# A change to a kernel

A Trainium2 kernel in raw Bass. Each change is traced through the code before it is run; then its result is given, and at the end why.

## The inputs

From the reference program:

~~~python
kernel_name = 'mk_xattn_ffn_d1_seqx_r4_ca4cc9'
~~~

The reference program's inputs, by name, type and shape:

~~~text
x: float32 [2, 512, 256]
ctx_1024: float32 [2, 1024, 256]
L0_xattn_W_Q: float32 [256, 256]
L0_xattn_b_Q: float32 [256]
L0_xattn_W_K: float32 [256, 256]
L0_xattn_b_K: float32 [256]
L0_xattn_W_V: float32 [256, 256]
L0_xattn_b_V: float32 [256]
L0_xattn_W_O: float32 [256, 256]
L0_xattn_b_O: float32 [256]
L0_ffn_router_w: float32 [8, 256]
L0_ffn_router_bias: float32 [8]
L0_ffn_sw1: float32 [256, 512]
L0_ffn_sw3: float32 [256, 512]
L0_ffn_sw2: float32 [512, 256]
L0_ffn_ew1: float32 [8, 256, 256]
L0_ffn_ew2: float32 [8, 256, 256]
~~~

## The kernel

This version passes the check below. Parts that the changes do not touch are left out, as marked.

~~~python
from contextlib import ExitStack
import concourse.bass as bass
from concourse import mybir
F32 = mybir.dt.float32
F32R = mybir.dt.float32r
BF16 = mybir.dt.bfloat16
ALU = mybir.AluOpType
ACT = mybir.ActivationFunctionType
AX = mybir.AxisListType
P = 128
B, S, T, D = 2, 512, 1024, 256
NH, DK = 16, 16
NE, HS = 8, 512
N = 512
KT = D // P
GH = 4
NG = B * NH // GH
HG = NH // GH
QT = S // P
KP = T // P // 2
UG = GH * KP
NU = NG * UG
LEAD = 20
TERMS = 6
KROWS = TERMS * DK
EPS = 1e-5
SLOTS = 3
# ... lines 28 to 34 stand in the diff
            ("K", 0, 1, 0), ("K", 0, 1, 1), ("Q", 0, 1, 0)] + [("V", 0, i, 0) for i in range(4)]
    jobs += [("T", 1, 0, 0), ("T", 1, 1, 0)]
# ... lines 37 to 39 left out
    NJ = len(jobs)
    kq_jobs = [j for j in jobs if j[0] in "KQ"]
    kq_of = {j: c for c, j in enumerate(kq_jobs)}
    def job_frees(i, upto):
        return sum(1 for n in range(upto) if n % 4 == i)
    def around_unit(n):
# ... lines 46 to 71 left out
        if n == 6 * UG + 8:
            todo += [("xpose2", 0)]
# ... lines 74 to 87 stand in the diff
            steps.append(("unit", n))
        steps += around_unit(n)
    pairs = [(tb, k) for tb in range(2) for k in range(4 + NE)]
    steps += [("h", 0), ("h", 1), ("sums", NG - 1), ("norm", NG - 1), ("h", 2), ("h", 3), ("oproj", 1)]
    for p in range(4, len(pairs)):
        tb, k = pairs[p]
# ... lines 94 to 100 left out
        elif k > 4:
            steps.append(("y", tb * (NE + 1) + k - 4))
# ... lines 103 to 115 stand in the diff
    def entry_of_pair(p):
        tb, k = pairs[p]
        return tb * (4 + 2 * NE) + (k if k < 4 else 4 + 2 * (k - 4))
    NSW = 6
# ... lines 120 to 122 left out
    EARLY = NSW + EW
# ... lines 124 to 128 left out
    with ExitStack() as ctx:
        def sb(name, shape, dt):
            return ctx.enter_context(nc.sbuf_tensor(name, shape, dt))
        def sem(name):
# ... lines 133 to 140 stand in the diff
        WH = sb("WH", [P, 10, N], F32R)
        XT = sb("XT", [P, 8, N], F32R)
        PB = sb("PB", [P, PR, 2 * N], F32)
        VA = sb("VA", [P, B, 8, NH, DK + 1], F32)
        QS = [sb(f"QS{i}", [P, GH, S], BF16) for i in range(SLOTS)]
# ... lines 146 to 158 stand in the diff
        stats = sb("stats", [P, 8, 6], F32)
        mv = sb("mv", [P, 8, 2], F32)
        ve = sb("ve", [P, 8], F32)
        lnv = sb("lnv", [P, 8], F32)
        rstd0 = sb("rstd0", [P, 8], F32)
# ... lines 164 to 171 stand in the diff
        desc = sb("desc", [P, NE], F32)
        comb = sb("comb", [P, 8, NE], F32)
        sums16 = sb("sums16", [P, GH * N // P], F32)
        rsum16 = sb("rsum16", [P, GH * N // P], F32)
        xn = KS[2][:, :, :].bitcast(F32).rearrange("p a b -> p (a b)").rearrange("p (t d) -> p t d", d=D)
        craw = PB[:, 0:4, :].rearrange("p a b -> p (a b)").rearrange("p (k t) -> p k t", k=KT)
        wraw = PB[:, 4:6, :].rearrange("p a b -> p (a b)").rearrange("p (w k n) -> p w k n", w=4, k=KT)
        woraw = PB[:, 6, :].rearrange("p (g n) -> p g n", g=HG)
# ... lines 180 to 185 left out
        xt_hl = [XT[:, 4 * i:4 * i + 4, :].rearrange("p (k b) n -> p k b n", b=2) for i in range(2)]
# ... lines 187 to 194 left out
        ks_d = nc.dram_tensor("ks_d", (B, 2, 3, 2, DK, GH, T), BF16, kind="Internal").ap()
        ld_x = sem("ld_x")
# ... lines 197 to 204 stand in the diff
        acc_zero = sem("acc_zero")
# ... lines 206 to 212 left out
        pool_split = sem("pool_split")
        pool_chain = sem("pool_chain")
        jobs_done = sem("jobs_done")
        job_free = [sem(f"job_free{i}") for i in range(4)]
        xt_hi = sem("xt_hi")
        kq_hi = sem("kq_hi")
        kq_mid = sem("kq_mid")
        kq_split = sem("kq_split")
        kq_stored = [sem(f"kq_stored{c}") for c in range(len(kq_jobs))]
        stk_loaded = [sem(f"stk_loaded{i}") for i in range(SLOTS)]
        bias_loaded = [sem(f"bias_loaded{i}") for i in range(2)]
        ring_full = sem("ring_full")
        ring_empty = sem("ring_empty")
        negm_ready = sem("negm_ready")
        scores_done = sem("scores_done")
        exp_done = sem("exp_done")
        pv_done = sem("pv_done")
        u_ready = sem("u_ready")
# ... lines 231 to 235 left out
        t2_hi = sem("t2_hi")
        rt_logits = sem("rt_logits")
        su_loaded = sem("su_loaded")
        su_recip = sem("su_recip")
        ru_loaded = sem("ru_loaded")
        ru_zero = sem("ru_zero")
        bvw_added = sem("bvw_added")
        rt_exp = sem("rt_exp")
        h_full = sem("h_full")
# ... lines 245 to 254 stand in the diff
        def _(sp):
            cT = ctxT.rearrange("(k p) t -> p k t", p=P)
            sp.dma_start(wraw[:, WK], wkT.rearrange("(k p) n -> p k n", p=P)).then_inc(ld_w[WK], 16)
            for tb in range(2):
                sp.dma_start(craw[:, :, tb * N:(tb + 1) * N], cT[:, :, tb * N:(tb + 1) * N]).then_inc(ld_ctx[tb], 16)
            sp.dma_start(x_sb[:, :, :], x.rearrange("(t p) d -> p t d", p=P)).then_inc(ld_x, 16)
            sp.dma_start(wraw[:, WQ], wqT.rearrange("(k p) n -> p k n", p=P)).then_inc(ld_w[WQ], 16)
            sp.dma_start(wraw[:, WV], wvT.rearrange("(k p) n -> p k n", p=P)).then_inc(ld_w[WV], 16)
            sp.dma_start(craw[:, :, T:], cT[:, :, T:]).then_inc(ld_ctx[2], 16)
            def load_stack(g):
                b, hg, s = g // HG, g % HG, g % SLOTS
                if hg % 2 == 0:
                    for c in range(kq_count(b, hg // 2), kq_count(b, hg // 2) + 3):
                        sp.wait_ge(kq_stored[c], 16)
# ... lines 269 to 275 stand in the diff
                    sp.dma_start(QS[s][rows, :, :].rearrange("r j t -> r (j t)"),
                                 qs_d[b, hg // 2, 3 - n:4 - n, hg % 2].rearrange("o d j t -> o d (j t)")
                                 .broadcast_to([n, DK, GH * S])).then_inc(stk_loaded[s], 16)
# ... lines 279 to 282 left out
            def load_bias(g):
                sp.wait_ge(ring_empty, ring_at[("negmax", g)] + 1)
                for c in range(2):
                    sp.dma_start(QS[g % SLOTS][KROWS + c:KROWS + c + 1, :, :],
                                 nrow[GH * c:GH * c + GH, g % 2, :]).then_inc(bias_loaded[g % 2], 16)
            def load_chunk(c):
                if c >= 2:
                    sp.wait_ge(w_split, c - 1)
                dst = RAW[:, c % 2, :]
                if c >= 4:
                    dst = dst.rearrange("p (k n) -> p k n", k=2)
                sp.dma_start(dst, chunk_src(c)).then_inc(wraw_loaded[c % 2], 16)
# ... lines 295 to 310 stand in the diff
                if g + SLOTS < NG:
                    load_stack(g + SLOTS)
                sp.wait_ge(u_ready, g + 1)
# ... lines 314 to 323 stand in the diff
        @block.gpsimd
        def _(pool):
            k = 0
# ... lines 327 to 334 stand in the diff
            pool.wait_ge(const_step, 3)
# ... lines 336 to 341 left out
            pool.wait_ge(consts, 1 + NE + 3)
# ... lines 343 to 358 stand in the diff
            pool.memset(KS[2][KROWS:KROWS + 2, :, :], 1.0).then_inc(ones2, 1)
            pool.wait_ge(ones2, 1)
            pool.wait_ge(xn_ready, 8)
            pool.wait_ge(bvw_added, 1)
            for t in range(8):
                pool.tensor_tensor(x_sb[:, t, :], x_sb[:, t, :], bo_sb[:, :], ALU.add).then_inc(bo_added, 1)
            def split_chunk(c):
                pool.wait_ge(wraw_loaded[c % 2], 16 * (c // 2 + 1))
                if c < NSW:
                    hi, lo = SWH[:, c, 0:N], SWH[:, c, N:]
                else:
                    s = (c - NSW) % EW
                    hi, lo = R1[:, s, 0:N], R1[:, s, N:]
                    if c == NSW:
# ... lines 373 to 385 stand in the diff
                split_chunk(c)
        @block.scalar
        def _(act):
            chain = [0]
            def link(ins):
# ... lines 391 to 407 stand in the diff
                act.activation(rstd0[:, :], lnv[:, :], ACT.Exp, scale=-0.5).then_inc(rstd_guess, 1)
            def split_high(i):
                it = splits[i]
                if it[0] == "w":
                    act.wait_ge(ld_w[it[1]], 16)
                    act.activation(w_hl[it[1]][0], wraw[:, it[1]], ACT.Copy).then_inc(split_hi, 1)
# ... lines 414 to 417 left out
            def job(n):
                kind, b, m, tb = jobs[n]
                if kind == "T":
                    act.wait_ge(jobs_done, n + 1)
                    act.activation(xt_hl[0][:, m, b, :], bank[n % 4][:, :], ACT.Copy).then_inc(xt_hi, 1)
                if kind == "V":
                    act.wait_ge(jobs_done, n + 1)
                    act.activation(VA[:, b, 2 * m:2 * m + 2, :, 0:DK],
                                   bank[n % 4].rearrange("p (t h d) -> p t h d", t=2, h=NH), ACT.Copy)\
                       .then_inc(job_free[n % 4], 1)
                if kind in "KQ":
# ... lines 429 to 452 stand in the diff
                if p == 0:
                    act.wait_ge(pv_done, 2 * (NU // 4 - 1))
# ... lines 455 to 461 left out
            for st in steps:
# ... lines 463 to 471 left out
                elif st[0] == "evac":
# ... lines 473 to 476 left out
                    else:
                        act.wait_ge(kq_split, len(kq_jobs))
                        act.wait_ge(acc_zero, 1)
                    act.activation(U, acc, ACT.Copy).then_inc(u_ready, 1)
                elif st[0] == "norm":
                    g = st[1]
                    act.wait_ge(ring_empty, ring_at[("sums", g)] + 1)
# ... lines 484 to 501 stand in the diff
                    act.activation(rt[:, 1, 4 * b:4 * b + 4], rt[:, 0, 4 * b:4 * b + 4], ACT.Exp, scale=-1.0)\
# ... lines 503 to 506 left out
        def _(dve):
            chain = [0]
            def link(ins):
# ... lines 510 to 516 stand in the diff
                link(last)
                for t in tiles:
                    last = dve.bn_aggr(mv[:, t, :], stats[:, t, :])
                link(last)
                dve.tensor_scalar(ve[:, :], mv[:, :, 1], EPS, None, ALU.add).then_inc(var_ready, 1)
# ... lines 522 to 540 left out
            def job(n):
                kind, b, m, tb = jobs[n]
                if kind == "T":
                    i = 2 * b + m
                    dve.wait_ge(xt_hi, i + 1)
                    dve.tensor_tensor(xt_hl[1][:, m, b, :], bank[n % 4][:, :], raw(xt_hl[0][:, m, b, :]), ALU.subtract)\
                        .then_inc(job_free[n % 4], 1)
                if kind in "KQ":
# ... lines 549 to 559 stand in the diff
                b = st[1]
                ts = slice(4 * b, 4 * b + 4)
                (lg, e_, s_, sel_, eq, w_, oh, oh2, both, prod) = (rt[:, i, ts] for i in range(10))
# ... lines 563 to 577 stand in the diff
                rbv = rb_sb[:, :].rearrange("p (o e) -> p o e", o=1)
# ... lines 579 to 602 left out
            def hidden(p):
                tb, k = pairs[p]
                for i in range(1 if k < 4 else 2):
# ... lines 606 to 609 left out
                    if k < 4:
# ... lines 611 to 648 stand in the diff
            def xt_low(i, b, src):
# ... lines 650 to 657 stand in the diff
                    dve.wait_ge(ld_x, 16)
# ... lines 659 to 663 left out
                        normalise(t)
# ... lines 665 to 697 stand in the diff
                elif st[0] == "recip":
# ... lines 699 to 701 left out
                    dve.reciprocal(rsum16[:, :], sums16[:, :]).then_inc(su_recip, 1)
# ... lines 703 to 714 stand in the diff
                    add_y(st[1])
        @block.tensor
        def _(pe):
# ... lines 718 to 721 left out
            def job(n):
                kind, b, m, tb = jobs[n]
                o = bank[n % 4]
# ... lines 725 to 732 stand in the diff
                elif kind == "T":
# ... lines 734 to 751 left out
                else:
                    pe.wait_ge(split_lo, 5 if b == 0 else 7)
                    for t in range(2):
                        c0 = b * T + (2 * m + t) * P
                        for kt in range(KT):
# ... lines 757 to 770 stand in the diff
                elif st[0] == "unit":
# ... lines 772 to 775 left out
                    if r == 0:
                        pe.wait_ge(bias_loaded[g % 2], 32 * (g // 2 + 1))
# ... lines 778 to 811 stand in the diff
                                         nhl[:, g % 2, qt].rearrange("p c j -> p (c j)"), identb[:, :],
                                         start=True, stop=True)
                    last.then_inc(ring_full, 1)
                elif st[0] == "pv":
# ... lines 816 to 822 stand in the diff
                            else:
                                pe.wait_ge(acc_zero, 1)
                    b, hg = g // HG, g % HG
                    for j in range(GH):
                        last = pe.matmul(acc[32 * j:32 * j + DK + 1, :], VA[:, b, 2 * kp + kk, GH * hg + j, :],
                                         PB[:, (4 * q + j) % PR, kk * N:(kk + 1) * N],
                                         start=(kp == 0 and kk == 0), stop=(kp == KP - 1 and kk == 1))
# ... lines 830 to 885 stand in the diff
                        else:
# ... lines 887 to 898 left out
                    r.then_inc(h_full, 1)
# ... lines 900 to 912 stand in the diff
                            else:
                                w, c0 = R1[:, (2 * (tb * NE + k - 1) + 1) % EW, :], i * D
# ... lines 915 to 921 stand in the diff
    return sum(1 for i in range(p + 1) if i % 2 == p % 2 and pairs[i][1] < 4)
_OUTS = [((1024, 256), 'float32')]
def kernel(**inputs):
# ... lines 925 to 928 left out
    nc = _bacc.Bacc("TRN2", target_bir_lowering=False, num_devices=1)
# ... lines 930 to 943 stand in the diff
    arrays, args = {}, []
    for name, v in data.items():
        v = _np.ascontiguousarray(v)
        arrays[f"in_{name}_dram"] = v
        args.append(nc.dram_tensor(f"in_{name}_dram", v.shape, _mybir.dt.from_np(v.dtype), kind="ExternalInput").ap())
    args.append(nc.dram_tensor("out_0_dram", (B * S, D), F32, kind="ExternalOutput").ap())
# ... lines 950 to 952 left out
~~~

## The check

Each version is built for the chip and then run in the instruction-level simulator with its race detector on. The run must end, and the outputs must be finite and agree with the reference within bounds. A version can fail by a data race, a semaphore race, a deadlock, NaN or inf, wrong values, a read of memory that it has not written, or a refusal by the build. The simulator fills memory that was never written with NaN and refuses most reads of bytes that still belong to an earlier tile. The race detector takes semaphore waits and drains, with what follows from them, as order. Queue order serves between TensorE's matmuls and transposes, except in the row-tile case below; on another engine it does not order a compute instruction's write after an earlier compute instruction's read, whatever the distance. It also counts as data races, when nothing orders them, two engines on one PSUM bank and 32-partition quadrant, reads included; two matmuls from different row tiles of one tiling mode into one bank and quadrant; and two Pool instructions in which different Q7 cores both read or both write the same 16 partitions, the cores being counted from each operand's start partition. A wait on an engine's compute instruction covers its earlier compute instructions. Most reads of SBUF or PSUM bytes last written under another tensor's name are refused, padding included.

## Change 1, to the kernel above

~~~diff
--- before.py
+++ after.py
@@ -28,7 +28,7 @@
 PR = 8
 HR = 7
 EW = 6
-def xattn_ffn(nc, x, ctxT, bqkT, wqT, wkT, wvT, bvT, woT, bo, rwT, rbias, sw1, sw3, sw2, ew1, ew2, out):
+def xattn_ffn(nc, x, ctxT, wqT, wkT, wvT, woP, smalls, bias_rows, sw1, sw3, sw2, ew1, ew2, out):
     splits = [("w", 0), ("c", 0, 0), ("c", 0, 1), ("w", 1), ("w", 2), ("c", 1, 0), ("c", 1, 1)]
     NSP = len(splits)
     jobs = [("K", 0, 0, 0), ("K", 0, 0, 1), ("T", 0, 0, 0), ("T", 0, 1, 0), ("Q", 0, 0, 0),
@@ -74,14 +74,19 @@
         if n == 6 * UG + 13:
             todo += [("router", 0)]
         return todo
-    steps = [("split", i) for i in range(3)] + [("stats", 0), ("split", 3), ("job", 0), ("job", 1), ("norm1", 0)]
-    steps += [("job", 2), ("job", 3), ("job", 4), ("split", 4), ("job", 5), ("norm1", 1), ("split", 5), ("split", 6)]
+    steps = [("split", i) for i in range(3)] + [("stats", 0), ("job", 0), ("job", 1), ("mid", 0), ("norm1", 0)]
+    steps += [("split", 3), ("mid", 1), ("job", 2), ("job", 3), ("mid", 2), ("mid", 3), ("job", 4), ("split", 4)]
+    steps += [("job", 5), ("mid", 4), ("norm1", 1), ("job", 6), ("mid", 5), ("split", 5), ("job", 7), ("mid", 6)]
+    steps += [("split", 6), ("mid", 7)]
     m = 0
-    for n in range(6, NJ):
+    for n in range(8, NJ):
         steps.append(("job", n))
-        if n >= 11:
-            for m in range(2 * (n - 11), min(2 * (n - 11) + 2, UG)):
-                steps.append(("max", m))
+        if m < UG and n >= 9:
+            steps.append(("max", m))
+            m += 1
+        if n > 8:
+            steps.append(("mid", n - 1))
+    steps += [("mid", NJ - 1), ("clear",)] + [("max", i) for i in range(m, UG)]
     steps += [("negmax", 0)] + [("max", m) for m in range(UG, LEAD)]
     for n in range(NU + 6):
         if n < NU:
@@ -103,13 +108,10 @@
         elif k == 0:
             steps.append(("y", tb * (NE + 1) - 1))
     steps.append(("y", 2 * (NE + 1) - 1))
-    ring_at, NR, turn_at = {}, 0, {}
+    ring_at = {}
     for st in steps:
-        if st[0] in ("max", "negmax", "sums", "oproj") or st in (("xpose2", 0), ("router", 0)):
-            ring_at[st] = NR
-            NR += 2 if st[0] in ("max", "oproj", "xpose2") else 1
-        elif st[0] in ("y", "xpose2", "router"):
-            turn_at[st] = len(turn_at)
+        if st[0] in ("max", "negmax", "sums", "oproj", "xpose2", "router", "y"):
+            ring_at[st] = len(ring_at)
     def y_of_entry(i):
         tb, k = i // (4 + 2 * NE), i % (4 + 2 * NE)
         return tb * (NE + 1) + (0 if k < 4 else 1 + (k - 4) // 2)
@@ -133,8 +135,7 @@
             return ctx.enter_context(nc.semaphore(name))
         psum = ctx.enter_context(nc.psum_tensor("psum", [P, 8, N], F32))
         bank = [psum[:, i, :] for i in range(8)]
-        ring = bank[4:7]
-        acc = bank[7]
+        acc = bank[3]
         x_sb = sb("x_sb", [P, 8, D], F32)
         R1 = sb("R1", [P, 8, 1024], F32R)
         SWH = sb("SWH", [P, NSW, 1024], F32R)
@@ -146,13 +147,13 @@
         KS = [sb(f"KS{i}", [P, GH, T], BF16) for i in range(SLOTS)]
         RAW = sb("RAW", [P, 2, N], F32)
         TMP = sb("TMP", [P, 4, N], F32)
-        PARTS = sb("PARTS", [P, 2, 3, N], BF16)
-        bv_sb = sb("bv_sb", [P, HG], F32)
-        bo_sb = sb("bo_sb", [P, D], F32)
-        bqk = sb("bqk", [P, 4], F32)
-        rw_raw = sb("rw_raw", [P, KT, NE], F32)
+        PARTS = sb("PARTS", [P, 3, 3, N], BF16)
+        small = sb("small", [P, 4 + HG + KT * NE], F32)
+        bqk, bv_sb = small[:, 0:4], small[:, 4:4 + HG]
+        rw_raw = small[:, 4 + HG:].rearrange("p (k e) -> p k e", k=KT)
+        rows = sb("rows", [P, D + NE], F32)
+        bo_sb, rb_sb = rows[:, 0:D], rows[:, D:]
         rw = sb("rw", [P, 2, KT, NE], F32R)
-        rb_sb = sb("rb_sb", [P, NE], F32)
         ident = sb("ident", [P, P], F32)
         identb = sb("identb", [P, P], BF16)
         sel = sb("sel", [P, P], F32)
@@ -164,8 +165,7 @@
         nt1 = sb("nt1", [P, 8], F32)
         nt2 = sb("nt2", [P, 8], F32)
         rstd = sb("rstd", [P, 8], F32)
-        mx = sb("mx", [P, 2, GH, QT, 2], F32)
-        negm = sb("negm", [P, GH, QT], F32)
+        negm = sb("negm", [P, 2, GH, QT], F32)
         nhl = sb("nhl", [P, 2, QT, 2, GH], BF16)
         one8 = sb("one8", [P, 4 * NE], F32)
         rs = sb("rs", [P, 8, 8], F32)
@@ -197,8 +197,8 @@
         ld_ctx = [sem(f"ld_ctx{i}") for i in range(3)]
         ld_w = [sem(f"ld_w{w}") for w in range(3)]
         ld_wo = sem("ld_wo")
-        ld_bias = sem("ld_bias")
-        ld_rw = sem("ld_rw")
+        ld_small = sem("ld_small")
+        ld_rows = sem("ld_rows")
         consts = sem("consts")
         const_step = sem("const_step")
         ones2 = sem("ones2")
@@ -245,10 +245,10 @@
         h_free = [sem(f"h_free{i}") for i in range(2)]
         g_ready = sem("g_ready")
         ht_ready = sem("ht_ready")
-        turn_full = sem("turn_full")
-        turn_free = sem("turn_free")
         stored = sem("stored")
         block = ctx.enter_context(nc.Block())
+        def ring_bank(st, i=0):
+            return bank[4 + 2 * (ring_at[st] % 2) + i]
         def kq_count(b, m):
             return 3 * (2 * b + m)
         @block.sync
@@ -269,7 +269,7 @@
                 if g == 2:
                     sp.wait_ge(jobs_done, jobs.index(("T", 1, 1, 0)) + 1)
                 if g >= SLOTS:
-                    sp.wait_ge(scores_done, UG * (g - SLOTS + 1))
+                    sp.wait_ge(scores_done, 2 * UG * (g - SLOTS + 1))
                 row = 0
                 for n in (3, 2, 1):
                     rows = slice(row, row + n * DK)
@@ -295,16 +295,15 @@
             for c, (kind, b, m, tb) in enumerate(kq_jobs):
                 sp.wait_ge(kq_split, c + 1)
                 dst = qs_d[b, m] if kind == "Q" else ks_d[b, m, :, :, :, :, tb * N:(tb + 1) * N]
-                sp.dma_start(dst.rearrange("p l d j t -> (l d j) p t"), PARTS[:, c % 2, :, :])\
+                sp.dma_start(dst.rearrange("p l d j t -> (l d j) p t"), PARTS[:, c % 3, :, :])\
                     .then_inc(kq_stored[c], 16)
                 if c == 2:
                     load_stack(0)
+                if c == 4:
                     load_stack(1)
-                if c == 5:
+                if c == 8:
                     load_stack(2)
             load_bias(0)
-            for c in range(EARLY):
-                load_chunk(c)
             for g in range(NG):
                 if g + 1 < NG:
                     load_bias(g + 1)
@@ -314,10 +313,12 @@
                 sp.dma_start(sums16[:, :], U[DK::32, :]).then_inc(su_loaded, 16)
                 sp.wait_ge(su_recip, g + 1)
                 sp.dma_start(RU[DK::32, :], rsum16[:, :]).then_inc(ru_loaded, 16)
+                for c in range(2 * g, min(2 * g + 2, EARLY)):
+                    load_chunk(c)
             for c in range(EARLY, NCH):
                 load_chunk(c)
             for tb in range(2):
-                sp.wait_ge(turn_free, turn_at[("y", (tb + 1) * (NE + 1) - 1)] + 1)
+                sp.wait_ge(ring_empty, ring_at[("y", (tb + 1) * (NE + 1) - 1)] + 1)
                 sp.dma_start(out.rearrange("(t p) d -> p t d", p=P)[:, 4 * tb:4 * tb + 4, :],
                              x_sb[:, 4 * tb:4 * tb + 4, :]).then_inc(stored, 16)
             sp.wait_ge(stored, 32)
@@ -327,8 +328,6 @@
             for t in (ident, identb, sel):
                 pool.memset(t[:, :], 0.0).then_inc(const_step, 1)
             pool.memset(RU, 0.0).then_inc(ru_zero, 1)
-            pool.memset(bv_sb[:, :], 0.0).then_inc(ru_zero, 1)
-            pool.memset(woraw, 0.0).then_inc(const_step, 1)
             pool.memset(VA[:, :, :, :, DK:DK + 1], 1.0).then_inc(consts, 1)
             for e in range(NE):
                 pool.memset(desc[:, e:e + 1], float(NE - e)).then_inc(consts, 1)
@@ -343,16 +342,16 @@
             for s in range(2):
                 pool.memset(KS[s][KROWS:KROWS + 2, :, :], 1.0).then_inc(consts, 1)
                 pool.wait_ge(consts, 1 + NE + 3 + s + 1)
-            pool.wait_ge(ld_rw, 32)
-            pool.tensor_scalar(rw[:, 0], rw_raw[:, :, :], 1.0, 1.0, ALU.mult, ALU.mult).then_inc(pool_chain, 1)
-            pool.wait_ge(ld_wo, 16 * GH)
+            pool.wait_ge(ld_small, 16)
+            pool.tensor_scalar(rw[:, 0], rw_raw, 1.0, 1.0, ALU.mult, ALU.mult).then_inc(pool_chain, 1)
+            pool.wait_ge(ld_wo, 16)
             pool.tensor_scalar(wo_hl[0], woraw, 1.0, 1.0, ALU.mult, ALU.mult).then_inc(pool_chain, 1)
             pool.wait_ge(pool_chain, 2)
-            pool.tensor_tensor(rw[:, 1], rw_raw[:, :, :], raw(rw[:, 0]), ALU.subtract).then_inc(pool_split, 1)
+            pool.tensor_tensor(rw[:, 1], rw_raw, raw(rw[:, 0]), ALU.subtract).then_inc(pool_split, 1)
             pool.tensor_tensor(wo_hl[1], woraw, raw(wo_hl[0]), ALU.subtract).then_inc(pool_split, 1)
             for c in range(len(kq_jobs)):
                 pool.wait_ge(kq_mid, c + 1)
-                pool.tensor_tensor(PARTS[:, c % 2, 2, :], TMP[:, c % 2, :], PARTS[:, c % 2, 1, :], ALU.subtract)\
+                pool.tensor_tensor(PARTS[:, c % 3, 2, :], TMP[:, c % 3, :], PARTS[:, c % 3, 1, :], ALU.subtract)\
                     .then_inc(kq_split, 1)
             pool.wait_ge(jobs_done, jobs.index(("T", 1, 1, 0)) + 1)
             pool.wait_ge(kq_split, len(kq_jobs))
@@ -373,13 +372,13 @@
                         pool.wait_ge(jobs_done, NJ)
                     if c >= EARLY:
                         q = (c - EARLY) // 2
-                        pool.wait_ge(turn_full, turn_at[("y", q // NE * (NE + 1) + 1 + q % NE)] + 1)
+                        pool.wait_ge(ring_full, ring_at[("y", q // NE * (NE + 1) + 1 + q % NE)] + 1)
                 pool.tensor_scalar(hi, RAW[:, c % 2, :], 1.0, 1.0, ALU.mult, ALU.mult).then_inc(pool_chain, 1)
                 pool.wait_ge(pool_chain, 3 + c)
                 pool.tensor_tensor(lo, RAW[:, c % 2, :], raw(hi), ALU.subtract).then_inc(w_split, 1)
-            for c in range(EARLY):
-                split_chunk(c)
             for g in range(NG):
+                for c in range(2 * g, min(2 * g + 2, EARLY)):
+                    split_chunk(c)
                 pool.wait_ge(a_hi, g + 1)
                 pool.tensor_tensor(ao[g % HG][1], RC, raw(ao[g % HG][0]), ALU.subtract).then_inc(a_lo, 1)
             for c in range(EARLY, NCH):
@@ -391,17 +390,10 @@
                 chain[0] += 1
                 ins.then_inc(act_chain, 1)
                 act.wait_ge(act_chain, chain[0])
-            act.dma_start(bqk[:, :], bqkT).then_inc(ld_bias, 16)
-            act.dma_start(bo_sb[:, :], bo.rearrange("(a n) -> a n", a=1).broadcast_to([P, D])).then_inc(ld_bias, 16)
-            act.dma_start(rw_raw[:, :, :], rwT.rearrange("(k p) n -> p k n", p=P)).then_inc(ld_rw, 16)
-            act.dma_start(rb_sb[:, :], rbias.rearrange("(a n) -> a n", a=1).broadcast_to([P, NE])).then_inc(ld_rw, 16)
-            act.wait_ge(const_step, 4)
-            for j in range(GH):
-                act.dma_start(woraw[32 * j:32 * j + DK, :, :],
-                              woT.rearrange("(g j d) n -> j d g n", g=HG, j=GH)[j]).then_inc(ld_wo, 16)
-            act.wait_ge(ru_zero, 2)
-            for j in range(GH):
-                act.dma_start(bv_sb[32 * j:32 * j + DK, :], bvT[:, j, :]).then_inc(ld_bias, 16)
+            act.dma_start(small[:, :], smalls).then_inc(ld_small, 16)
+            act.dma_start(woraw, woP).then_inc(ld_wo, 16)
+            act.dma_start(rows[:, :], bias_rows.rearrange("(a n) -> a n", a=1).broadcast_to([P, D + NE]))\
+               .then_inc(ld_rows, 16)
             def first_rstd(n):
                 act.wait_ge(var_ready, n)
                 link(act.activation(lnv[:, :], ve[:, :], ACT.Ln))
@@ -429,24 +421,24 @@
                     c = kq_of[jobs[n]]
                     act.wait_ge(jobs_done, n + 1)
                     if c == 0:
-                        act.wait_ge(ld_bias, 16 * (2 + GH))
-                    if c >= 2:
-                        act.wait_ge(kq_split, c - 1)
-                        act.wait_ge(kq_stored[c - 2], 16)
+                        act.wait_ge(ld_small, 16)
+                    if c >= 3:
+                        act.wait_ge(kq_split, c - 2)
+                        act.wait_ge(kq_stored[c - 3], 16)
                     bias = bqk[:, m:m + 1] if kind == "Q" else bqk[:, 2 + m:3 + m]
-                    act.activation(TMP[:, c % 2, :], bank[n % 4][:, :], ACT.Identity, bias=bias).then_inc(kq_hi, 1)
-                    act.activation(PARTS[:, c % 2, 0, :], bank[n % 4][:, :], ACT.Identity, bias=bias)\
+                    act.activation(TMP[:, c % 3, :], bank[n % 4][:, :], ACT.Identity, bias=bias).then_inc(kq_hi, 1)
+                    act.activation(PARTS[:, c % 3, 0, :], bank[n % 4][:, :], ACT.Identity, bias=bias)\
                         .then_inc(job_free[n % 4], 1)
             def unit(n):
-                act.wait_ge(scores_done, n + 1)
                 if n >= PR:
                     act.wait_ge(pv_done, 2 * (n // 4) - 2)
                 elif n == 0:
                     act.wait_ge(pool_split, 2)
                     act.wait_ge(split_lo, NSP)
-                e = 2 * (n % 2)
-                act.activation(PB[:, n % PR, :], psum[:, e:e + 2, :].rearrange("p a b -> p (a b)"), ACT.Exp,
-                               scale=DK ** -0.5).then_inc(exp_done, 1)
+                for i in range(2):
+                    act.wait_ge(scores_done, 2 * n + i + 1)
+                    act.activation(PB[:, n % PR, i * N:(i + 1) * N], bank[(2 * n + i) % 3], ACT.Exp,
+                                   scale=DK ** -0.5).then_inc(exp_done, 1)
             def hidden(p):
                 tb, k = pairs[p]
                 act.wait_ge(h_full, p + 1)
@@ -484,18 +476,13 @@
                     if g == 0:
                         act.wait_ge(jobs_done, NJ)
                     if g == HG:
-                        act.wait_ge(ring_full, ring_at[("oproj", 0)] + 2)
+                        act.wait_ge(ring_full, ring_at[("oproj", 0)] + 1)
                     act.activation(ao[g % HG][0], RC, ACT.Copy).then_inc(a_hi, 1)
                 elif st[0] == "xpose2":
                     b = st[1]
+                    act.wait_ge(ring_full, ring_at[st] + 1)
                     for i in range(2):
-                        if b == 0:
-                            act.wait_ge(ring_full, ring_at[st] + i + 1)
-                            src = ring[(ring_at[st] + i) % 3]
-                        else:
-                            act.wait_ge(turn_full, turn_at[st] + 1)
-                            src = bank[4 + 2 * (turn_at[st] % 2) + i]
-                        act.activation(xt_hl[0][:, i, b, :], src, ACT.Copy).then_inc(t2_hi, 1)
+                        act.activation(xt_hl[0][:, i, b, :], ring_bank(st, i), ACT.Copy).then_inc(t2_hi, 1)
                 elif st[0] == "router":
                     b = st[1]
                     act.wait_ge(rt_logits, b + 1)
@@ -510,7 +497,6 @@
                 chain[0] += 1
                 ins.then_inc(dve_chain, 1)
                 dve.wait_ge(dve_chain, chain[0])
-            dve.memset(acc[:, :], 0.0).then_inc(acc_zero, 1)
             def layer_stats(n, tiles):
                 for t in tiles:
                     last = dve.bn_stats(stats[:, t, :], x_sb[:, t, :])
@@ -549,11 +535,11 @@
                     c = kq_of[jobs[n]]
                     dve.wait_ge(kq_hi, c + 1)
                     dve.wait_ge(job_free[n % 4], n // 4 + 1)
-                    link(dve.tensor_tensor(TMP[:, c % 2, :], TMP[:, c % 2, :], PARTS[:, c % 2, 0, :], ALU.subtract))
-                    dve.tensor_copy(PARTS[:, c % 2, 1, :], TMP[:, c % 2, :]).then_inc(kq_mid, 1)
+                    link(dve.tensor_tensor(TMP[:, c % 3, :], TMP[:, c % 3, :], PARTS[:, c % 3, 0, :], ALU.subtract))
+                    dve.tensor_copy(PARTS[:, c % 3, 1, :], TMP[:, c % 3, :]).then_inc(kq_mid, 1)
                 if kind == "B":
                     dve.wait_ge(jobs_done, n + 1)
-                    dve.wait_ge(ld_bias, 16 * (2 + GH))
+                    dve.wait_ge(ld_rows, 16)
                     dve.tensor_tensor(bo_sb[:, :], bank[n % 4][:, 0:D], bo_sb[:, :], ALU.add)\
                        .then_inc(bvw_added, 1)
             def route(st):
@@ -563,15 +549,13 @@
                 dst = comb[:, ts, :]
                 if b == 0:
                     dve.wait_ge(consts, 14)
-                    dve.wait_ge(ld_rw, 32)
-                    src = ring_wait(st)
-                else:
-                    dve.wait_ge(turn_full, turn_at[st] + 1)
-                    src = bank[4 + 2 * (turn_at[st] % 2)]
+                    dve.wait_ge(ld_rows, 16)
+                ring_wait(st)
+                src = ring_bank(st)
                 ins = dve.tensor_copy(lg, src[:, 0:4 * NE].rearrange("p (t e) -> p t e", e=NE))
                 ins.then_inc(rt_logits, 1)
                 dve.wait_ge(rt_logits, b + 1)
-                dve.tensor_copy(rs[:, 0, 0:1], lg[:, 0, 0:1]).then_inc(ring_empty if b == 0 else turn_free, 1)
+                dve.tensor_copy(rs[:, 0, 0:1], lg[:, 0, 0:1]).then_inc(ring_empty, 1)
                 dve.wait_ge(rt_exp, b + 1)
                 bc = lambda v: v.broadcast_to([P, 4, NE])
                 col = lambda i: rs[:, i, ts].rearrange("p (t o) -> p t o", o=1)
@@ -611,38 +595,36 @@
                         dve.tensor_tensor(gt, gt, bank[2 * (p % 2) + 1], ALU.mult).then_inc(h_free[p % 2], 1)
                         dve.wait_ge(h_free[p % 2], shared_before(pairs, p))
                     if e >= HR:
-                        dve.wait_ge(turn_full, turn_at[("y", y_of_entry(e - HR))] + 1)
+                        dve.wait_ge(ring_full, ring_at[("y", y_of_entry(e - HR))] + 1)
                     elif e == 2:
-                        dve.wait_ge(ring_full, ring_at[("oproj", 1)] + 2)
+                        dve.wait_ge(ring_full, ring_at[("oproj", 1)] + 1)
                     link(dve.tensor_copy(hi, gt))
                     dve.tensor_tensor(lo, gt, raw(hi), ALU.subtract).then_inc(ht_ready, 1)
             def add_y(y):
                 tb, k = y // (NE + 1), y % (NE + 1)
-                turn = turn_at[("y", y)]
-                dve.wait_ge(turn_full, turn + 1)
+                ring_wait(("y", y))
                 for t in range(4):
-                    src = bank[4 + 2 * (turn % 2) + t // 2][:, (t % 2) * D:(t % 2 + 1) * D]
+                    src = ring_bank(("y", y), t // 2)[:, (t % 2) * D:(t % 2 + 1) * D]
                     dst = x_sb[:, 4 * tb + t, :]
                     if k == 0:
                         last = dve.tensor_tensor(dst, src, dst, ALU.add)
                     else:
                         last = dve.scalar_tensor_tensor(out=dst, in0=src, scalar=comb[:, 4 * tb + t, k - 1:k],
                                                         in1=dst, op0=ALU.mult, op1=ALU.add)
-                last.then_inc(turn_free, 1)
-                dve.wait_ge(turn_free, turn + 1)
-            def ring_wait(st, i=0):
-                dve.wait_ge(ring_full, ring_at[st] + i + 1)
-                return ring[(ring_at[st] + i) % 3]
+                last.then_inc(ring_empty, 1)
+                dve.wait_ge(ring_empty, ring_at[("y", y)] + 1)
+            def ring_wait(st):
+                dve.wait_ge(ring_full, ring_at[st] + 1)
             def maxima(m):
                 g, r = m // UG, m % UG
-                for half in range(2):
-                    src = ring_wait(("max", m), half)
-                    dve.tensor_reduce(mx[:, g % 2, r // QT, r % QT, half:half + 1], src[:, :], AX.X, ALU.max)\
-                        .then_inc(ring_empty, 1)
+                ring_wait(("max", m))
+                k0 = 4 + 2 * (ring_at[("max", m)] % 2)
+                dve.tensor_reduce(negm[:, g % 2, r // QT, r % QT:r % QT + 1],
+                                  psum[:, k0:k0 + 2, :].rearrange("p a n -> p (a n)"), AX.X, ALU.max, negate=True)\
+                   .then_inc(ring_empty, 1)
                 if r == UG - 1:
-                    dve.wait_ge(ring_empty, ring_at[("max", m)] + 2)
-                    link(dve.tensor_reduce(negm[:, :, :], mx[:, g % 2], AX.X, ALU.max, negate=True))
-                    nv = negm[:, :, :].rearrange("p j q -> p q j")
+                    dve.wait_ge(ring_empty, ring_at[("max", m)] + 1)
+                    nv = negm[:, g % 2].rearrange("p j q -> p q j")
                     link(dve.tensor_copy(nhl[:, g % 2, :, 0, :], nv))
                     dve.tensor_tensor(nhl[:, g % 2, :, 1, :], nv, nhl[:, g % 2, :, 0, :], ALU.subtract)\
                        .then_inc(negm_ready, 1)
@@ -650,8 +632,11 @@
                 dve.wait_ge(t2_hi, 2 * b + i + 1)
                 return dve.tensor_tensor(xt_hl[1][:, i, b, :], src, raw(xt_hl[0][:, i, b, :]), ALU.subtract)
             for st in steps:
-                if st[0] == "job":
+                if st[0] == "mid":
                     job(st[1])
+                elif st[0] == "clear":
+                    dve.wait_ge(job_free[3], job_frees(3, NJ))
+                    dve.memset(acc, 0.0).then_inc(acc_zero, 1)
                 elif st[0] == "split":
                     split_low(st[1])
                 elif st[0] == "stats":
@@ -665,33 +650,34 @@
                 elif st[0] == "ln2":
                     b = st[1]
                     if b == 0:
-                        dve.wait_ge(scores_done, 6 * UG)
-                    dve.wait_ge(ring_empty, ring_at[("oproj", b)] + 2)
+                        dve.wait_ge(scores_done, 2 * 6 * UG)
+                    dve.wait_ge(ring_empty, ring_at[("oproj", b)] + 1)
                     layer_stats(2 + b, range(4 * b, 4 * b + 4))
                     refine_rstd(2 + b)
                     for t in range(4 * b, 4 * b + 4):
                         normalise(t)
                 elif st[0] == "xpose2":
                     b = st[1]
-                    if b == 0:
-                        for i in range(2):
-                            xt_low(i, b, ring_wait(st, i)).then_inc(ring_empty, 1)
-                    else:
-                        xt_low(0, b, bank[4 + 2 * (turn_at[st] % 2)])
-                        xt_low(1, b, bank[5 + 2 * (turn_at[st] % 2)]).then_inc(turn_free, 1)
+                    ring_wait(st)
+                    xt_low(0, b, ring_bank(st, 0))
+                    xt_low(1, b, ring_bank(st, 1)).then_inc(ring_empty, 1)
                 elif st[0] == "router":
                     route(st)
                 elif st[0] == "max":
                     maxima(st[1])
                 elif st[0] == "negmax":
                     g = st[1]
-                    src = ring_wait(st)
+                    ring_wait(st)
+                    src = ring_bank(st)
+                    if g == 0:
+                        dve.wait_ge(kq_split, len(kq_jobs))
                     if g >= 2:
                         dve.wait_ge(bias_loaded[g % 2], 32 * (g // 2))
                     dve.tensor_copy(nrow[:, g % 2, :], src[0:2 * GH, :]).then_inc(ring_empty, 1)
                 elif st[0] == "sums":
                     g = st[1]
-                    src = ring_wait(st)
+                    ring_wait(st)
+                    src = ring_bank(st)
                     if g:
                         dve.wait_ge(a_lo, g)
                     dve.tensor_tensor(RC, src[:, :], U, ALU.mult).then_inc(ring_empty, 1)
@@ -703,12 +689,12 @@
                 elif st[0] == "oproj":
                     b = st[1]
                     dve.wait_ge(bo_added, 8)
+                    ring_wait(st)
                     for i in range(2):
-                        src = ring_wait(st, i)
                         t = 4 * b + 2 * i
                         dst = x_sb[:, t:t + 2, :]
-                        dve.tensor_tensor(dst, src[:, :].rearrange("p (t n) -> p t n", t=2), dst, ALU.add)\
-                           .then_inc(ring_empty, 1)
+                        last = dve.tensor_tensor(dst, ring_bank(st, i).rearrange("p (t n) -> p t n", t=2), dst, ALU.add)
+                    last.then_inc(ring_empty, 1)
                 elif st[0] == "h":
                     hidden(st[1])
                 elif st[0] == "y":
@@ -725,8 +711,8 @@
                 if n >= 4:
                     pe.wait_ge(job_free[n % 4], n // 4)
                 if kind == "B":
-                    pe.wait_ge(ld_bias, 16 * (2 + GH))
-                    pe.wait_ge(ld_wo, 16 * GH)
+                    pe.wait_ge(ld_small, 16)
+                    pe.wait_ge(ld_wo, 16)
                     for hg in range(HG):
                         r = pe.matmul(o[:, 0:D], bv_sb[:, hg:hg + 1].broadcast_to([P, P]), woraw[:, hg, :],
                                       start=(hg == 0), stop=(hg == HG - 1))
@@ -757,14 +743,9 @@
                             r = product(o[:, t * D:(t + 1) * D], [c[:, kt, c0:c0 + P] for c in ctx_hl],
                                         [w[:, kt, :] for w in w_hl[WV]], kt == 0, kt == KT - 1)
                 r.then_inc(jobs_done, 1)
-            def ring_wait(st, i=0):
-                at = ring_at[st] + i
-                if at >= 3:
-                    pe.wait_ge(ring_empty, at - 2)
-                return ring[at % 3]
-            def turn_wait(st):
-                if turn_at[st] >= 2:
-                    pe.wait_ge(turn_free, turn_at[st] - 1)
+            def ring_wait(st):
+                if ring_at[st] >= 2:
+                    pe.wait_ge(ring_empty, ring_at[st] - 1)
             for st in steps:
                 if st[0] == "job":
                     job(st[1])
@@ -778,34 +759,30 @@
                         if g == 2:
                             pe.wait_ge(ones2, 1)
                         pe.wait_ge(stk_loaded[s], 96 * (g // SLOTS + 1))
-                    if n < 2:
-                        for i in range(2):
-                            bk = 2 * n + i
-                            last_job = NJ - 1 - (NJ - 1 - bk) % 4
-                            if jobs[last_job][0] == "B":
-                                pe.wait_ge(bvw_added, 1)
-                            pe.wait_ge(job_free[bk], job_frees(bk, NJ) - (jobs[last_job][0] == "B"))
-                    else:
-                        pe.wait_ge(exp_done, n - 1)
                     for i in range(2):
+                        t = 2 * n + i
+                        if t < 3:
+                            pe.wait_ge(job_free[t], job_frees(t, NJ))
+                        else:
+                            pe.wait_ge(exp_done, t - 2)
                         k0 = (2 * kp + i) * P
-                        last = pe.matmul(bank[2 * (n % 2) + i][:, :], KS[s][0:KROWS + 2, j, k0:k0 + P],
-                                         QS[s][0:KROWS + 2, j, :], start=True, stop=True)
-                    last.then_inc(scores_done, 1)
+                        pe.matmul(bank[t % 3], KS[s][0:KROWS + 2, j, k0:k0 + P], QS[s][0:KROWS + 2, j, :],
+                                  start=True, stop=True).then_inc(scores_done, 1)
                 elif st[0] == "max":
                     m = st[1]
                     g, r = m // UG, m % UG
                     s, j, qt = g % SLOTS, r // QT, r % QT
                     if r == 0:
                         pe.wait_ge(stk_loaded[s], 96 * (g // SLOTS + 1))
+                    ring_wait(st)
                     for half in range(2):
-                        o = ring_wait(st, half)
-                        pe.matmul(o[:, :], QS[s][0:KROWS, j, qt * P:(qt + 1) * P],
-                                  KS[s][0:KROWS, j, half * N:(half + 1) * N], start=True, stop=True)\
-                          .then_inc(ring_full, 1)
+                        last = pe.matmul(ring_bank(st, half), QS[s][0:KROWS, j, qt * P:(qt + 1) * P],
+                                         KS[s][0:KROWS, j, half * N:(half + 1) * N], start=True, stop=True)
+                    last.then_inc(ring_full, 1)
                 elif st[0] == "negmax":
                     g = st[1]
-                    o = ring_wait(st)
+                    ring_wait(st)
+                    o = ring_bank(st)
                     pe.wait_ge(negm_ready, g + 1)
                     for qt in range(QT):
                         last = pe.matmul(o[0:2 * GH, qt * P:(qt + 1) * P],
@@ -816,7 +793,7 @@
                     q, kk = st[1:]
                     g, kp = q // KP, q % KP
                     if kk == 0:
-                        pe.wait_ge(exp_done, 4 * q + 4)
+                        pe.wait_ge(exp_done, 2 * (4 * q + 4))
                         if kp == 0:
                             if g:
                                 pe.wait_ge(u_ready, g)
@@ -830,56 +807,52 @@
                     last.then_inc(pv_done, 1)
                 elif st[0] == "sums":
                     g = st[1]
-                    o = ring_wait(st)
+                    ring_wait(st)
+                    o = ring_bank(st)
                     pe.wait_ge(ru_loaded, 16 * (g + 1))
                     pe.matmul(o[:, :], sel[:, :], RU, start=True, stop=True).then_inc(ring_full, 1)
                 elif st[0] == "oproj":
                     b = st[1]
                     pe.wait_ge(a_lo, HG * (b + 1))
                     pe.wait_ge(pool_split, 2)
+                    ring_wait(st)
                     for i in range(2):
-                        o = ring_wait(st, i)
+                        o = ring_bank(st, i)
                         for t in range(2):
                             t0 = (2 * i + t) * P
                             for hg in range(HG):
                                 last = product(o[:, t * D:(t + 1) * D], [a[:, t0:t0 + P] for a in ao[hg]],
                                                [w[:, hg, :] for w in wo_hl], hg == 0, hg == HG - 1)
-                        last.then_inc(ring_full, 1)
+                    last.then_inc(ring_full, 1)
                 elif st[0] == "xpose2":
                     b = st[1]
                     pe.wait_ge(xn_ready, 8 + 4 * b + 4)
-                    if b:
-                        turn_wait(st)
+                    ring_wait(st)
                     for i in range(2):
-                        o = bank[4 + 2 * (turn_at[st] % 2) + i] if b else ring_wait(st, i)
                         for t in range(4):
-                            r = pe.transpose(o[:, t * P:(t + 1) * P], xn[:, 4 * b + t, i * P:(i + 1) * P], ident[:, :])
-                        if b == 0:
-                            r.then_inc(ring_full, 1)
-                    if b:
-                        r.then_inc(turn_full, 1)
+                            r = pe.transpose(ring_bank(st, i)[:, t * P:(t + 1) * P],
+                                             xn[:, 4 * b + t, i * P:(i + 1) * P], ident[:, :])
+                    r.then_inc(ring_full, 1)
                 elif st[0] == "router":
                     b = st[1]
-                    if b:
-                        pe.wait_ge(turn_free, turn_at[("xpose2", 1)] + 1)
-                        turn_wait(st)
-                        o = bank[4 + 2 * (turn_at[st] % 2)]
-                    else:
-                        pe.wait_ge(ring_empty, ring_at[("xpose2", 0)] + 2)
-                        o = ring_wait(st)
+                    pe.wait_ge(ring_empty, ring_at[("xpose2", b)] + 1)
+                    ring_wait(st)
+                    o = ring_bank(st)
                     for t in range(4):
                         for kt in range(KT):
                             r = product(o[:, t * NE:(t + 1) * NE], [v[:, kt, b, t * P:(t + 1) * P] for v in xt_hl],
                                         [rw[:, u, kt, :] for u in range(2)], kt == 0, kt == KT - 1)
-                    r.then_inc(turn_full if b else ring_full, 1)
+                    r.then_inc(ring_full, 1)
                 elif st[0] == "h":
                     p = st[1]
                     tb, k = pairs[p]
                     if p == 0:
-                        pe.wait_ge(exp_done, NU)
+                        pe.wait_ge(exp_done, 2 * NU)
                         pe.wait_ge(w_split, NSW)
+                    if p == 1:
+                        pe.wait_ge(u_ready, NG)
                     if tb and k == 0:
-                        pe.wait_ge(turn_free, turn_at[("xpose2", 1)] + 1)
+                        pe.wait_ge(ring_empty, ring_at[("xpose2", 1)] + 1)
                     if p >= 2:
                         if pairs[p - 2][1] < 4:
                             pe.wait_ge(h_free[p % 2], shared_before(pairs, p - 2))
@@ -900,13 +873,11 @@
                 elif st[0] == "y":
                     y = st[1]
                     tb, k = y // (NE + 1), y % (NE + 1)
-                    if y == 0:
-                        pe.wait_ge(ring_empty, NR)
-                    turn_wait(st)
+                    ring_wait(st)
                     ents = [tb * (4 + 2 * NE) + i for i in (range(4) if k == 0 else (2 + 2 * k, 3 + 2 * k))]
                     pe.wait_ge(ht_ready, ents[-1] + 1)
                     for t in range(4):
-                        o = bank[4 + 2 * (turn_at[st] % 2) + t // 2][:, (t % 2) * D:(t % 2 + 1) * D]
+                        o = ring_bank(st, t // 2)[:, (t % 2) * D:(t % 2 + 1) * D]
                         for i, e in enumerate(ents):
                             if k == 0:
                                 w, c0 = SWH[:, 4 + i // 2, :], (i % 2) * D
@@ -915,7 +886,7 @@
                             r = product(o, [h[:, t * P:(t + 1) * P] for h in hid[e % HR]],
                                         [w[:, u * N + c0:u * N + c0 + D] for u in range(2)],
                                         i == 0, i == len(ents) - 1)
-                    r.then_inc(turn_full, 1)
+                    r.then_inc(ring_full, 1)
 def raw(ap):
     return ap.bitcast(F32)
 def shared_before(pairs, p):
@@ -930,14 +901,21 @@
     a = {k: _np.asarray(v) for k, v in inputs.items()}
     def by_d(v):
         return v.reshape(-1, HG, GH, DK).transpose(0, 1, 3, 2).reshape(v.shape)
+    def padded(v):
+        rows = v.reshape(HG, GH, DK, -1).transpose(1, 2, 0, 3)
+        out = _np.zeros((GH, 32, HG, v.shape[-1]), v.dtype)
+        out[:, :DK] = rows
+        return out.reshape(P, HG, -1)
     data = {
         "x": a["x"].reshape(B * S, D),
         "ctxT": a["ctx_1024"].reshape(B * T, D).T,
-        "bqkT": _np.stack([by_d(a["L0_xattn_b_Q"]), by_d(a["L0_xattn_b_K"])]).reshape(2 * KT, P).T,
-        "wqT": by_d(a["L0_xattn_W_Q"].T), "wkT": by_d(a["L0_xattn_W_K"].T),
-        "wvT": a["L0_xattn_W_V"].T, "bvT": a["L0_xattn_b_V"].reshape(HG, GH, DK).transpose(2, 1, 0),
-        "woT": a["L0_xattn_W_O"].T, "bo": a["L0_xattn_b_O"],
-        "rwT": a["L0_ffn_router_w"].T, "rbias": a["L0_ffn_router_bias"],
+        "wqT": by_d(a["L0_xattn_W_Q"].T), "wkT": by_d(a["L0_xattn_W_K"].T), "wvT": a["L0_xattn_W_V"].T,
+        "woP": padded(a["L0_xattn_W_O"].T),
+        "smalls": _np.concatenate([
+            by_d(a["L0_xattn_b_Q"]).reshape(KT, P).T, by_d(a["L0_xattn_b_K"]).reshape(KT, P).T,
+            padded(a["L0_xattn_b_V"][:, None])[:, :, 0],
+            a["L0_ffn_router_w"].T.reshape(KT, P, NE).transpose(1, 0, 2).reshape(P, KT * NE)], axis=1),
+        "bias_rows": _np.concatenate([a["L0_xattn_b_O"], a["L0_ffn_router_bias"]]),
         "sw1": a["L0_ffn_sw1"], "sw3": a["L0_ffn_sw3"], "sw2": a["L0_ffn_sw2"],
         "ew1": a["L0_ffn_ew1"], "ew2": a["L0_ffn_ew2"],
     }
~~~

### Trace

1. Hunks in order.
 - Signature: packed `woP`, `smalls`, `bias_rows`.
 - Steps: `mid` and `clear` are new; jobs 6 and 7 move up.
 - Ring: one `ring_at` replaces ring plus turn; `ring_bank` gives bank pairs 4,5 and 6,7. `acc` moves from bank 7 to bank 3.
 - Buffers: `PARTS` gets 3 slots; `small` and `rows` replace four tiles; `mx` goes, `negm` gets two slots.
 - SP: stack loads at c = 2, 4, 8; early chunks move into the g loop.
 - Pool: waits on `ld_small` and `ld_wo` 16; early chunk splits move into the g loop.
 - ACT: three input DMAs; K/Q slots by `c % 3`; `unit` makes two activations on banks `(2 * n + i) % 3`.
 - DVE: the `acc` memset moves to `clear`; jobs run at `mid`; ring waits are rewritten.
 - PE: the ring waits are rewritten; the first three score tiles wait on `job_free[t]`.
 - Host: `padded` packs the inputs.

2. Packed inputs. `padded` gives (GH, 32, HG, n), reshaped to (128, 4, n). `woraw` is `PB[:, 6, :]` seen as [128, 4, 256], which matches `woP`. `smalls` has 2 + 2 + 4 + 16 = 24 columns, and `small` has 4 + 4 + 16 = 24. `bias_rows` is 256 + 8 = 264. The padded rows are zeros from the host, so the removed memsets of `bv_sb` and `woraw` leave no unwritten byte. `const_step` now ends at 3 after the three memsets, the count that Pool's `wait_ge(const_step, 3)` asks for. Each load has its own semaphore and each reader waits for 16, the full DMA count.

3. K/Q rotation. For c = 3, ACT waits `kq_split` >= 1 and `kq_stored[0]` >= 16 before writing `TMP[:, 0]` and `PARTS[:, 0]`. Pool's split of c = 0 has then read `TMP` and written its part, and the store has read all of it. For c = 11 the waits are `kq_split` 9 and `kq_stored[8]`, the same slot 2. `TMP` has four slots, so index 2 exists. This rotation holds.

4. Does the `mid` lag break bank reuse among jobs? PE job 4 uses bank 0 and waits `job_free[0]` >= 1, which ACT's second activation of job 0 gives without DVE. Job 6 uses bank 2 and needs the free from T job 2, a DVE increment at `("mid", 2)`. That stands before `("job", 6)` in the list. Later, job n's `mid` comes one job behind, while reuse is four jobs behind, so no cycle arises there.

5. Ring. Entry r waits `ring_empty >= r - 1`, so entry 2 reuses banks 4,5 after entry 0's single release. A `max` counts one fill and one release for both halves, and DVE releases after its reduction over two banks. The first trip, `max` 0 on banks 4,5, has no `ring_empty` wait. The counts agree.

6. Score tiles. Unit n makes tiles t = 2n and 2n + 1 on bank t % 3. Tile 3 waits `exp_done >= 1`, the read of tile 0; tile 200 waits 198, the read of tile 197. ACT waits `scores_done >= t + 1`. The pv wait is 2(4q + 4), which covers four units. That is sound in steady state; the first three tiles are left.

7. The first tiles. The removed lines were:
 `last_job = NJ - 1 - (NJ - 1 - bk) % 4`
 `if jobs[last_job][0] == "B": pe.wait_ge(bvw_added, 1)`
 `pe.wait_ge(job_free[bk], job_frees(bk, NJ) - (jobs[last_job][0] == "B"))`
The new line is `pe.wait_ge(job_free[t], job_frees(t, NJ))` for t = 0, 1, 2. The new `clear` has `dve.wait_ge(job_free[3], job_frees(3, NJ))` for bank 3. So all four banks now wait on the full count. `job_frees` is `sum(1 for n in range(upto) if n % 4 == i)`, which counts every kind of job. Does every job increment `job_free`?

8. Increments by kind.
 - T: DVE's subtract, `.then_inc(job_free[n % 4], 1)`.
 - V: ACT's copy into `VA`, the same increment.
 - K and Q: ACT's second activation, the same.
 - B: DVE's `tensor_tensor(bo_sb, bank[n % 4][:, 0:D], bo_sb, ALU.add)` with `.then_inc(bvw_added, 1)` only.
 ACT's `job` has no B branch, and PE ends a job with `jobs_done` only. So B's bank gets one increment fewer than `job_frees` counts.

9. Is B in the list, and where? Part of the list (lines 37 to 39) is left out, unchanged. Pool waits `bvw_added >= 1`, and only B's add is printed as giving it, so B is there. PE's `if n >= 4: pe.wait_ge(job_free[n % 4], n // 4)` counts every predecessor on the bank, so a job after B on B's bank would already have hung the earlier version. B is therefore the last job of its bank. From the printed kinds, an estimate is 12 K/Q, 4 T, 8 V and B: NJ = 25, with B perhaps at 24 in bank 0. There 7 jobs would be counted and 6 increments arrive. The exact index does not matter, as the next step shows.

10. Follow both cases. If B's bank is 0, 1 or 2, PE stops at the score tile with that t, in unit 0 or 1, waiting for a count one above the final value. No later job exists to add one. Then `scores_done` stops, ACT's `unit` waits for ever, and `pv` follows. If B's bank is 3, DVE stops at `clear`: `acc_zero` never comes, and DVE reaches no further `max`, so PE stalls on `ring_empty`. Both are hangs. Could an unseen line add the missing increment? Lines 463 to 471 and 734 to 751 are left out and cannot be read, but the old subtraction of one for B says that none was counted on.

11. Remaining places. The removed `bvw_added` wait went with the B handling; it also ordered B's read before the reuse of its bank. The new `negmax` wait on `kq_split` comes after all `mid` steps, so it closes. PE's `u_ready >= NG` at p == 1 guards `acc` in bank 3, the second bank of pair 1, against ACT's last copy. The load and split of early chunks move together, two per g, on SP and Pool. Nothing here fails before the first score tiles.

12. Weighing. The pools, slots and ring close. The first-met fault is a wait for a `job_free` value that the B job never supplies, on one of the four banks, on every schedule. The forecast is that the simulator stops with PE or DVE waiting on `job_free`, a deadlock. The remaining doubt is the left-out lines.

Verdict before the run: it deadlocks (chance of passing: 7 in 100).

### Result

The version was refused by the build.

~~~text
AssertionError: ran out of SBUF while allocating tensor identb (dt.bfloat16[128, 128]); need 256B, have 96B (base=229248, top=229344)
  line 928, in kernel: xattn_ffn(nc, *args)
  line 158, in xattn_ffn: identb = sb("identb", [P, P], BF16)
  line 133, in sb: return ctx.enter_context(nc.sbuf_tensor(name, shape, dt))
~~~

## Trying a fix

The allocator is at 229248 of 229344: `identb` needs 256 B and 96 B remain. `PARTS` grew from 2 to 3 slots of 3 * 512 * 2 = 3072 B. The printed tensors from `identb` to `rsum16` need 2272 B, so trimming `identb` cannot help. Two slots return 3072 B. The third slot can lie in `RAW`, 4096 B, which likely nothing else uses until `load_chunk(0)`, now inside the g loop. A repair can make that load wait for the slot's stores; this keeps the three-slot rotation. Steps 7 to 10 also found a fault that the build stop hides: `job_frees` counts B, which increments only `bvw_added`. B can leave that count, while PE's score tile or DVE's `clear`, whichever is first on B's bank, must still follow B's read of it.

~~~diff
--- before.py
+++ after.py
@@ -42,5 +42,5 @@
     kq_of = {j: c for c, j in enumerate(kq_jobs)}
     def job_frees(i, upto):
-        return sum(1 for n in range(upto) if n % 4 == i)
+        return sum(1 for n in range(upto) if n % 4 == i and jobs[n][0] != "B")
     def around_unit(n):
         todo = []
@@ -146,7 +146,10 @@
         QS = [sb(f"QS{i}", [P, GH, S], BF16) for i in range(SLOTS)]
         KS = [sb(f"KS{i}", [P, GH, T], BF16) for i in range(SLOTS)]
-        RAW = sb("RAW", [P, 2, N], F32)
+        RAWB = sb("RAWB", [P, 2, 2 * N], BF16)
+        RAW = RAWB[:, :, :].bitcast(F32)
         TMP = sb("TMP", [P, 4, N], F32)
-        PARTS = sb("PARTS", [P, 3, 3, N], BF16)
+        PARTS = sb("PARTS", [P, 2, 3, N], BF16)
+        parts = [PARTS[:, 0, :, :], PARTS[:, 1, :, :],
+                 RAWB[:, :, :].rearrange("p a n -> p (a n)")[:, 0:3 * N].rearrange("p (l n) -> p l n", l=3)]
         small = sb("small", [P, 4 + HG + KT * NE], F32)
         bqk, bv_sb = small[:, 0:4], small[:, 4:4 + HG]
@@ -287,4 +290,7 @@
                                  nrow[GH * c:GH * c + GH, g % 2, :]).then_inc(bias_loaded[g % 2], 16)
             def load_chunk(c):
+                if c == 0:
+                    for j in range(2, len(kq_jobs), 3):
+                        sp.wait_ge(kq_stored[j], 16)
                 if c >= 2:
                     sp.wait_ge(w_split, c - 1)
@@ -296,5 +302,5 @@
                 sp.wait_ge(kq_split, c + 1)
                 dst = qs_d[b, m] if kind == "Q" else ks_d[b, m, :, :, :, :, tb * N:(tb + 1) * N]
-                sp.dma_start(dst.rearrange("p l d j t -> (l d j) p t"), PARTS[:, c % 3, :, :])\
+                sp.dma_start(dst.rearrange("p l d j t -> (l d j) p t"), parts[c % 3])\
                     .then_inc(kq_stored[c], 16)
                 if c == 2:
@@ -352,5 +358,5 @@
             for c in range(len(kq_jobs)):
                 pool.wait_ge(kq_mid, c + 1)
-                pool.tensor_tensor(PARTS[:, c % 3, 2, :], TMP[:, c % 3, :], PARTS[:, c % 3, 1, :], ALU.subtract)\
+                pool.tensor_tensor(parts[c % 3][:, 2, :], TMP[:, c % 3, :], parts[c % 3][:, 1, :], ALU.subtract)\
                     .then_inc(kq_split, 1)
             pool.wait_ge(jobs_done, jobs.index(("T", 1, 1, 0)) + 1)
@@ -428,5 +434,5 @@
                     bias = bqk[:, m:m + 1] if kind == "Q" else bqk[:, 2 + m:3 + m]
                     act.activation(TMP[:, c % 3, :], bank[n % 4][:, :], ACT.Identity, bias=bias).then_inc(kq_hi, 1)
-                    act.activation(PARTS[:, c % 3, 0, :], bank[n % 4][:, :], ACT.Identity, bias=bias)\
+                    act.activation(parts[c % 3][:, 0, :], bank[n % 4][:, :], ACT.Identity, bias=bias)\
                         .then_inc(job_free[n % 4], 1)
             def unit(n):
@@ -536,6 +542,6 @@
                     dve.wait_ge(kq_hi, c + 1)
                     dve.wait_ge(job_free[n % 4], n // 4 + 1)
-                    link(dve.tensor_tensor(TMP[:, c % 3, :], TMP[:, c % 3, :], PARTS[:, c % 3, 0, :], ALU.subtract))
-                    dve.tensor_copy(PARTS[:, c % 3, 1, :], TMP[:, c % 3, :]).then_inc(kq_mid, 1)
+                    link(dve.tensor_tensor(TMP[:, c % 3, :], TMP[:, c % 3, :], parts[c % 3][:, 0, :], ALU.subtract))
+                    dve.tensor_copy(parts[c % 3][:, 1, :], TMP[:, c % 3, :]).then_inc(kq_mid, 1)
                 if kind == "B":
                     dve.wait_ge(jobs_done, n + 1)
@@ -637,4 +643,5 @@
                 elif st[0] == "clear":
                     dve.wait_ge(job_free[3], job_frees(3, NJ))
+                    dve.wait_ge(bvw_added, 1)
                     dve.memset(acc, 0.0).then_inc(acc_zero, 1)
                 elif st[0] == "split":
@@ -762,4 +769,6 @@
                     for i in range(2):
                         t = 2 * n + i
+                        if t == 0:
+                            pe.wait_ge(bvw_added, 1)
                         if t < 3:
                             pe.wait_ge(job_free[t], job_frees(t, NJ))
~~~

The total falls 3072 B below the failing version, under that of the version that passed. The new wait in `load_chunk(0)` orders the chunk loads after the last reads of the third slot, and `bvw_added` arrives before `clear` in DVE's list. The risks are a left-out use of `RAW` or `PARTS` that the new views disturb, and an ordering slip elsewhere in this large change, hidden until now by the build stop. A pass is somewhat likelier than not. Chance of passing: 62 in 100.

The patched version passed the check.

The run confirms that the patched version fits, runs to its end and passes; it was not run on a chip. The patch cures the space fault and keeps the three-slot rotation. That `RAW` is idle before `load_chunk(0)` was a guess at left-out lines, which the pass bears out. The `bvw_added` waits and the new `job_frees` count were not tested alone, so that hang remains argued from code. DVE's wait is needed only if B's bank is 3.

## Why change 1 failed

The deciding rule is capacity: all SBUF tensors live at once must fit one partition. The Trainium skill's SBUF page gives about 208 KiB usable, 212992 bytes. The printed tensors now total 215008 bytes per partition; before the change they totalled 212128, which fits. The rule of the second fault, which no run showed, is that a wait may ask only for increments that some instruction gives.

On a chip. The build refuses this version, so no program exists and nothing reaches a chip.

The trace in hindsight. No step formed the space sum. Step 1 noted "`PARTS` gets 3 slots", and step 3 checked only its rotation, assuming that the third slot fits. All the shapes needed are printed. Step 11's "Nothing here fails before the first score tiles" holds of the waits that it lists, but not of the whole change. Step 12's "The pools, slots and ring close" was false, since the third slot does not fit, and so were its naming of the `job_free` wait as the first-met fault and its forecast of a deadlock in the simulator: the refusal by the build comes first. Step 1 also miscounted: `small` and `rows` replace five tiles, not four.

Steps 7 to 10 found a second fault, which never ran because the build stopped first. The printed code supports it: every job is counted, and B increments only `bvw_added`.

To carry over. When a change adds or enlarges an SBUF tensor in a kernel whose tiles already come near the usable size, add up every printed tile in bytes per partition, including what the same change removes, before tracing semaphores.
